# A change to a kernel

A Trainium2 kernel in raw Bass. Each change is traced through the code before it is run; then its result is given, and at the end why.

## The inputs

The reference program's inputs, by name, type and shape:

~~~text
x: float32 [16, 128, 128]
ctx_1024: float32 [16, 128, 128]
g_xattn: float32 [2]
g_ffn: float32 [2]
L0_xattn_w_q: float32 [128, 128]
L0_xattn_b_q: float32 [128]
L0_xattn_w_k: float32 [128, 128]
L0_xattn_b_k: float32 [128]
L0_xattn_w_v: float32 [128, 128]
L0_xattn_b_v: float32 [128]
L0_xattn_w_o: float32 [128, 128]
L0_xattn_b_o: float32 [128]
L0_ffn_gate_w: float32 [128, 64]
L0_ffn_shared_gate_w: float32 [128, 1]
L0_ffn_shared_gate_up_w: float32 [128, 512]
L0_ffn_shared_down_w: float32 [256, 128]
L0_ffn_expert_gate_up_w: float32 [64, 128, 128]
L0_ffn_expert_down_w: float32 [64, 64, 128]
L1_xattn_Wq: float32 [128, 128]
L1_xattn_bq: float32 [128]
L1_xattn_Wk: float32 [128, 128]
L1_xattn_bk: float32 [128]
L1_xattn_Wv: float32 [128, 128]
L1_xattn_bv: float32 [128]
L1_xattn_Wo: float32 [128, 128]
L1_xattn_bo: float32 [128]
L1_ffn_W: float32 [128, 128]
L1_ffn_b: float32 [128]
L1_ffn_V_r: float32 [128, 32]
L1_ffn_C: float32 [128, 32]
~~~

## The kernel

This version passes the check below. Parts that the changes do not touch are left out, as marked.

~~~python
from contextlib import ExitStack
import numpy as np
import concourse.bass as bass
from concourse import mybir
F32 = mybir.dt.float32
F16 = mybir.dt.float16
BF16 = mybir.dt.bfloat16
I32 = mybir.dt.int32
I16 = mybir.dt.int16
ALU = mybir.AluOpType
ACT = mybir.ActivationFunctionType
AXX = mybir.AxisListType.X
P = 128
NB = 16
D = 128
# ... lines 16 to 20 left out
EXPERTS, TOPK, CAP = 64, 8, 64
FE = 64
FS = 256
SLOTS = EXPERTS * CAP
EG = 16
NG = EXPERTS // EG
DIG = 8
# ... lines 28 to 34 stand in the diff
    p = np.arange(P)
    c[:, C_ID:C_ID + P] = np.eye(P)
    c[:, C_TRI:C_TRI + P] = p[:, None] < p[None, :]
# ... lines 38 to 44 stand in the diff
def program(nc, x, ctx, consts, wqkvo, bcol, brow, gates, gate_w, sgu, sdown, egu, edown,
            ffn_wt, ffn_vt, ffn_ct, out):
    with ExitStack() as es:
        def sb(name, shape, dt=F32):
            return es.enter_context(nc.sbuf_tensor(name, shape, dt))
        def sem(name):
            return es.enter_context(nc.semaphore(name))
        bank = [es.enter_context(nc.psum_tensor(f"bank{i}", [P, 512], F32)) for i in range(8)]
        table = nc.dram_tensor("token_table", (T + 1, ROW), F32).ap()
        parts = nc.dram_tensor("expert_parts", (T * TOPK, D), F32).ap()
        X = sb("X", [P, NB, D])
        CON = sb("CON", [P, NCONST])
        W = sb("W", [P, 2, 4, D])
        BC = sb("BC", [P, 2, 3])
        WV = [W[:, layer, 2, :] for layer in range(2)]
        WV_slots = [bass.AP(v.tensor, v.offset + 16, [v.ap[0], [32, J], [-16, 2], [1, 16]]) for v in WV]
        NBO = 3 * D
# ... lines 62 to 72 left out
        DIGS = sb("DIGS", [P, NG, DIG, EG], I16)
        ident = CON[:, C_ID:C_ID + P]
# ... lines 75 to 77 left out
        HL = sb("HL", [P, 2, 2, P], F16)
        SEL = sb("SEL", [P, 2, 2, G, P], F16)
        QS = sb("QS", [P, 2, G, P], F16)
        STORE_A = sb("STORE_A", [P, 2048])
        STORE_B = sb("STORE_B", [P, 2048])
        KS = sb("KS", [P, 2, G, P], F16)
        VM = sb("VM", [P, 2, G, D])
        VM_p = VM[:, :, :, :].rearrange("p b g d -> p b (g d)")
        VM_blocks = [bass.AP(v.tensor, v.offset, [v.ap[0], [32, J], [D + DH, G], [1, DH]]) for v in (VM_p[:, 0, :], VM_p[:, 1, :])]
        NM = sb("NM", [P, G, J], BF16)
# ... lines 88 to 90 left out
        CT_den = bass.AP(CT_v.tensor, CT_v.offset - 16, [CT_v.ap[0], [64, 4], [48, 2], [1, 2]])
# ... lines 92 to 95 left out
        MV = sb("MV", [P, NB, 2])
        MV_now = sb("MV_now", [P, 2])
        RS3 = sb("RS3", [P, NB, 1])
        RS = RS3[:, :, 0]
        VE = sb("VE", [P, NB])
        TB = sb("TB", [P, NB, ROW])
        XNT = sb("XNT", [P, T])
# ... lines 103 to 109 stand in the diff
        LM = sb("LM", [P, NB, EXPERTS])
        MASK = sb("MASK", [P, NB, EXPERTS], BF16)
        POS = ROUTE[:, 1, :, :]
        COUNT = ROUTE[:, 2, :, :]
        SLOT3 = ROUTE[:, 3, :, :].rearrange("p n e -> p (n e)").bitcast(I16).rearrange("p (w n e) -> p w n e", w=2, n=NB)
        SLOT, HI = SLOT3[:, 0, :, :], SLOT3[:, 1, :, :]
        LOW = sb("LOW", [P, NB, EXPERTS], I16)
        TOP = sb("TOP", [P, NB, 8])
        SUMS = sb("SUMS", [P, NB])
# ... lines 119 to 135 stand in the diff
        SH = sb("SH", [P, 4, D])
        PART = YS[:, 0:4 * TOPK, :].rearrange("p (b k) d -> p b (k d)", b=4)
        HALF = H1[:, :]
        QUARTER = TG[:, 0:256]
        YSUM = sb("YSUM", [P, 2, D])
        STATS_T = sb("STATS_T", [P, 2, 6])
        MV_T = sb("MV_T", [P, 2, 2])
        VAR_T = sb("VAR_T", [P, 2, 1])
        RS_T = sb("RS_T", [P, 2, 1])
        minus_half = sb("minus_half", [P, NB])
        FIRST = sb("FIRST", [1, 1])
        NTOP = sb("NTOP", [P, NB])
        TOPX = sb("TOPX", [P, NB, TOPK])
        ZERO = PART[:, 0, :]
        WF = sb("WF", [P, D])
# ... lines 151 to 157 stand in the diff
        ld_w0, sel_zero, vm_zero, sel_set = sem("ld_w0"), sem("sel_zero"), sem("vm_zero"), sem("sel_set")
        cx_in = [sem("cx_in0"), sem("cx_in1")]
        const_set, dve_set, bias_mm, bias_set = sem("const_set"), sem("dve_set"), sem("bias_mm"), sem("bias_set")
        gates_done = sem("gates_done")
        max_mm, max_got, score_mm, exp_done, pv_mm = (sem(n) for n in ("max_mm", "max_got", "score_mm", "exp_done", "pv_mm"))
        xn_done, tr_mm, xc_done = sem("xn_done"), sem("tr_mm"), sem("xc_done")
        qk_mm, hi_done, split_done = sem("qk_mm"), sem("hi_done"), sem("split_done")
        qs_mm, q_stacked = sem("qs_mm"), sem("q_stacked")
        ks_mm, k_stacked = sem("ks_mm"), sem("k_stacked")
        v_mm, v_done = sem("v_mm"), sem("v_done")
        recip_done, ctx_done, o_mm, x_done, stat_done, mv_done = (
            sem(n) for n in ("recip_done", "ctx_done", "o_mm", "x_done", "stat_done", "mv_done"))
        ctx_turned, ctx_scaled = sem("ctx_turned"), sem("ctx_scaled")
        aggr_done = sem("aggr_done")
        zero_set, zero_st = sem("zero_set"), sem("zero_st")
        e_var, e_rs, e_xn, e_tr, e_xt = (sem(n) for n in ("e_var", "e_rs", "e_xn", "e_tr", "e_xt"))
        m_lg, m_lgc, m_top, m_exp, m_step, m_mask, m_less, m_inv = (
            sem(n) for n in ("m_lg", "m_lgc", "m_top", "m_exp", "m_step", "m_mask", "m_less", "m_inv"))
# ... lines 176 to 184 stand in the diff
        p_first, p_step, p_sum, p_x, p_stat, p_aggr, p_var, p_rs = (
            sem(n) for n in ("p_first", "p_step", "p_sum", "p_x", "p_stat", "p_aggr", "p_var", "p_rs"))
        f_mm, f_x = sem("f_mm"), sem("f_x")
        f_st = sem("f_st")
        x_v = x.rearrange("(n p) d -> p n d", p=P)
# ... lines 190 to 196 stand in the diff
            if isinstance(value, int) and value <= 0:
                return
            eng.wait_ge(semaphore, value)
        def over_batches(eng, layer, step, peeled=2):
# ... lines 201 to 210 left out
        def _(sp):
            sp.dma_start(X[:, 0:4, :], x_v[:, 0:4, :]).then_inc(ld_x[0], 16)
            sp.dma_start(CON[:, :], consts).then_inc(ld_con, 16)
            def ctx_tile(i, p, B, last):
                wait(sp, tr_mm, B - 1)
                b = i * 2 + p
                sp.dma_start(CXB[:, p, :], ctx_v[b, :, :]).then_inc(cx_in[p], 16)
            for p in range(2):
                ctx_tile(0, p, p, False)
            for m in range(1, 4):
                sp.dma_start(X[:, 4 * m:4 * m + 4, :], x_v[:, 4 * m:4 * m + 4, :]).then_inc(ld_x[m], 16)
            sp.dma_start(GW[:, :], gate_w).then_inc(ld_shared, 16)
            sp.dma_start(SGU[:, :], sgu).then_inc(ld_shared, 16)
            sp.dma_start(SD[:, :, :], sdown.rearrange("(c p) d -> p c d", p=P)).then_inc(ld_shared, 16)
            sp.wait_ge(zero_set, 2)
# ... lines 226 to 232 stand in the diff
                later_loads(b)
            with sp.Fori(1, NB // 2) as i:
                for p in range(2):
                    ctx_tile(i, p, i * 2 + p, False)
                    later_loads(i * 2 + p)
            rows_v = table[1:T + 1, :].rearrange("(n p) r -> p n r", p=P)
            sp.wait_ge(e_xn, 5)
            sp.dma_start(rows_v[:, :, 0:D], TB[:, :, 0:D]).then_inc(m_tabw, 16)
            sp.wait_ge(m_w, 1)
            sp.wait_ge(m_dest, 1)
            sp.dma_start(rows_v[:, :, D:ROW], TB[:, :, D:ROW]).then_inc(m_tabw, 16)
            for p in range(2):
                ctx_tile(0, p, NB + p, False)
            sp.wait_ge(y_st, 16 * CH)
            def parts_tile(i, p, n):
                sp.dma_start(PART[:, p, :], parts_v[i * 2 + p, :, :]).then_inc(p_in[p], 16)
            for n in range(4):
                sp.dma_start(PART[:, n, :], parts_v[n, :, :]).then_inc(p_in[n], 16)
            for p in range(2):
                ctx_tile(1, p, NB + 2 + p, False)
            for p in range(2):
                sp.wait_ge(p_first, p + 1)
# ... lines 255 to 257 left out
            with sp.Fori(3, NB // 2) as i:
                for p in range(2):
                    wait(sp, p_step, i * 4 + (2 * p - 7))
                    parts_tile(i, p, i * 2 + p)
                    ctx_tile(i, p, i * 2 + (NB + p), False)
            for m in range(4):
                sp.wait_ge(f_x, m + 1)
                sp.dma_start(out_v[m], OT[:, m, :, :]).then_inc(f_st, 16)
            sp.wait_ge(f_st, 64)
        @block.gpsimd
        def _(pool):
# ... lines 269 to 271 left out
            pool.memset(ones_b[:, :], 1.0).then_inc(const_set, 1)
# ... lines 273 to 278 left out
                row = 16 * (s < 2) + s % 2
                pool.memset(ones[:, :, :, row:row + 1], 1.0).then_inc(vm_zero, 1)
            pool.wait_ge(p_rs, 1)
# ... lines 282 to 288 stand in the diff
            rsqrt_of_variances(2, 4, 8)
            rsqrt_of_variances(3, 8, NB)
            rsqrt_of_variances(4, 0, 12)
# ... lines 292 to 294 left out
            pool.tensor_tensor(TB[:, :, D + EXPERTS:ROW], COUNT[:, :, :],
                               CON[:, C_TOK8:C_TOK8 + NB].rearrange("p (n o) -> p n o", o=1).to_broadcast([P, NB, EXPERTS]),
                               ALU.add).then_inc(m_dest, 1)
            pool.wait_ge(m_exp, 4)
            pool.wait_ge(m_inv, 1)
            pool.tensor_tensor(TB[:, :, D:D + EXPERTS], LM[:, :, :],
                               SUMS[:, :].rearrange("p (n o) -> p n o", o=1).to_broadcast([P, NB, EXPERTS]),
                               ALU.mult).then_inc(m_w, 1)
            pool.wait_ge(zero_st, 16 * (NB + 1))
            pool.wait_ge(m_tabw, 32)
            for g in range(NG):
                pool.wait_ge(m_idx, 1)
# ... lines 307 to 313 stand in the diff
                    c = g * DIG + s
                    pool.wait_ge(g_ys, 2 * g + s // 4 + 1)
                    pool.indirect_dma_start(parts[:, :], bass.IndirectOffsetOnAxis(ap=DST[:, c:c + 1], axis=0),
                                            YS[:, c, :], None, bounds_check=T * TOPK - 1,
                                            oob_is_err=False).then_inc(y_st, 16)
            def tile_sum(p, n, arrived):
                pool.wait_ge(p_in[p], arrived)
                wait(pool, p_sum, n - 2)
                pool.tensor_tensor(HALF[:, :], PART[:, p, 0:512], PART[:, p, 512:1024], ALU.add).then_inc(p_step, 1)
                pool.wait_ge(p_step, n * 2 - 3)
                pool.tensor_tensor(QUARTER[:, :], HALF[:, 0:256], HALF[:, 256:512], ALU.add).then_inc(p_step, 1)
                pool.wait_ge(p_step, n * 2 - 2)
                wait(pool, p_x, n - 1)
                pool.tensor_tensor(YSUM[:, p % 2, :], QUARTER[:, 0:128], QUARTER[:, 128:256], ALU.add).then_inc(p_sum, 1)
# ... lines 328 to 348 left out
        def _(pe):
# ... lines 350 to 363 left out
            def qk_project(layer, p, B):
                wait(pe, xc_done, B + 1)
                for which in range(2):
                    mm = pe.matmul(bank[7][:, which * D:(which + 1) * D], W[:, layer, which, :],
                                   XC[:, p, which * D:(which + 1) * D], start=True, stop=True)
                mm.then_inc(qk_mm, 1)
            def stack(which, done, o):
                for g in range(G):
                    for part in range(2):
                        mm = pe.matmul(bank[o][:, g * P:(g + 1) * P], SEL[:, which, part, g, :], HL[:, which, part, :],
# ... lines 374 to 387 left out
            def first_max_pass(B):
                wait(pe, q_stacked, B + 1)
                wait(pe, k_stacked, B + 1)
                for c in range(J):
                    for g in range(2):
                        mm = max_matmul(0, g, c)
                        if c == J - 1:
                            mm.then_inc(max_mm, 1)
            def max_and_scores(pm, hm, p, h, B):
                wait(pe, max_got, B * 4 + (2 * h + 2))
                wait(pe, exp_done, B * 4 + 2 * h)
                for c in range(J):
                    for u in range(2):
                        mm = max_matmul(pm, 2 * hm + u, c)
# ... lines 402 to 411 left out
            def subtract_max(p, h, B):
                for g in (2 * h, 2 * h + 1):
                    t = bank[2 + g % 2]
                    for c in range(J):
                        mm = pe.matmul(t[:, c * P:(c + 1) * P], NM[:, g, c:c + 1].to_broadcast([P, P]), negid_b[:, :],
                                       start=False, stop=(c == J - 1), skip_group_check=True)
                    mm.then_inc(score_mm, 1)
            def weighted(p, h, B):
# ... lines 420 to 423 left out
                for g in (2 * h, 2 * h + 1):
                    r, slot = g // 2, (g + 2) % G
                    for j in range(J):
                        mm = pe.matmul(bank[6][32 * j:32 * j + 32, r * P:(r + 1) * P], VM[:, p, slot, 32 * j:32 * j + 32],
# ... lines 428 to 434 left out
            def transposed_tiles(layer, m):
                pe.wait_ge(e_xn, 5 * layer + m + 1)
                wait(pe, e_xt, 4 * layer + m)
                for n in range(4):
                    if 4 * m + n == NB - 1:
                        pe.wait_ge(e_xn, 5 * layer + 5)
                    mm = pe.transpose(bank[4][:, n * P:(n + 1) * P], TB[:, 4 * m + n, 0:D], ident)
                mm.then_inc(e_tr, 1)
            def logits(m):
                pe.wait_ge(ld_shared, 48)
                pe.wait_ge(e_xt, m + 1)
                for n in range(4):
                    t = 4 * m + n
                    mm = pe.matmul(bank[m][:, n * 65:(n + 1) * 65], XNT[:, t * P:(t + 1) * P], GW[:, :],
                                   start=True, stop=True)
                mm.then_inc(m_lg, 1)
            def last_products(m):
                pe.wait_ge(e_xt, 4 + m + 1)
                for n in range(4):
# ... lines 454 to 456 left out
                    mm = pe.matmul(bank[m][:, n * P:(n + 1) * P], ones_b[:, :], B3[:, 2 * D:NBO],
# ... lines 458 to 460 left out
            def attention(layer):
# ... lines 462 to 480 left out
                def step(i, p, B, last):
# ... lines 482 to 484 left out
                    for h in range(2):
# ... lines 486 to 512 left out
                        else:
# ... lines 514 to 526 left out
                            if b == 1 and layer == 0:
                                pe.wait_ge(const_set, 4)
# ... lines 529 to 531 left out
                        elif b != 0:
# ... lines 533 to 535 left out
                o_project(layer, 0, B0 + NB - 2)
                next_products[layer](2)
                o_project(layer, 1, B0 + NB - 1)
# ... lines 539 to 545 stand in the diff
                for n in range(4):
                    for c in range(2):
                        mm = pe.matmul(bank[4][:, n * P:(n + 1) * P], HS[:, c, n * P:(n + 1) * P], SD[:, c, :],
                                       start=(c == 0), stop=(c == 1))
                mm.then_inc(h_dn, 1)
# ... lines 551 to 554 left out
            for t in range(7):
                pe.matmul(bank[6][:, (t + 1) * 64:512], ones_b[:, :], MASK[:, t:t + 1, :].to_broadcast([P, 7 - t, 64]),
# ... lines 557 to 560 left out
            for t in range(8):
                pe.matmul(bank[7][:, :], ones_b[:, :], MASK[:, t:t + 1, :].to_broadcast([P, 8, 64]),
                          start=(t == 0), stop=False)
            logits(3)
            def token_numbers(t):
                pe.wait_ge(m_hot, t + 1)
                for g in range(NG):
                    mm = pe.matmul(bank[5][:, g * P:(g + 1) * P], HOT[:, 0, t, g, :, :],
                                   HOT[:, 1, t, g, :, :], start=(t == 0 and g == 0),
                                   stop=(t == NB - 1), skip_group_check=True)
                return mm
# ... lines 572 to 575 left out
            for t in range(8, 15):
                pe.matmul(bank[7][:, (t - 7) * 64:512], ones_b[:, :], MASK[:, t:t + 1, :].to_broadcast([P, 15 - t, 64]),
                          start=False, stop=False)
            pe.matmul(bank[7][:, :], tri_b[:, :], chosen, start=False, stop=False)
            pe.matmul(bank[7][:, :], off_b[:, :], chosen, start=False, stop=True).then_inc(m_pos, 1)
# ... lines 581 to 625 stand in the diff
            shared_up(0, 1)
            pe.wait_ge(h_act, 1)
            shared_up(1, 0)
            shared_down(0)
            pe.wait_ge(h_sh, 1)
# ... lines 631 to 655 stand in the diff
            pe.wait_ge(h_act, 5)
            shared_down(2)
            shared_up(3, 0)
# ... lines 659 to 665 stand in the diff
            last_products(3)
        @block.scalar
        def _(act):
            act.dma_start(W[:, 0, :, :], wqkvo[:, 0, :, :]).then_inc(ld_w0, 16)
            act.dma_start(BC[:, :, :], bcol).then_inc(ld_w0, 16)
            act.wait_ge(const_set, 1)
            act.activation(FIRST[:, :], ones_b[0:1, 0:1], ACT.Tanh)
            act.dma_start(W[:, 1, :, :], wqkvo[:, 1, :, :]).then_inc(ld_w, 16)
            act.dma_start(GT[:, :], gates.rearrange("(a n) -> a n", a=1).to_broadcast([P, 4])).then_inc(ld_b, 16)
            act.dma_start(BR[:, :], brow.rearrange("(a n) -> a n", a=1).to_broadcast([P, NBO])).then_inc(ld_b, 16)
# ... lines 676 to 678 left out
            def transposed(p, B, o=4):
                wait(act, tr_mm, B + 1)
                wait(act, v_mm, B - 1)
                act.activation(XC[:, p, :], bank[o][:, 0:2 * D], ACT.Copy).then_inc(xc_done, 1)
            def values(p, B, o=5):
                wait(act, v_mm, B + 1)
                wait(act, pv_mm, B * 4 - 4)
                act.activation(VM_blocks[p], bank[o][:, 0:D].rearrange("p (j g d) -> p j g d", j=J, g=G),
                               ACT.Copy).then_inc(v_done, 1)
# ... lines 688 to 762 left out
            def logit_exponentials(m):
                act.wait_ge(m_top, m + 1)
                for t in range(4 * m, 4 * m + 4):
                    ins = act.activation(LM[:, t, :], LG[:, t, :], ACT.Exp, bias=NTOP[:, t:t + 1])
                ins.then_inc(m_exp, 1)
# ... lines 768 to 773 left out
            act.activation(SG[:, :], SG[:, :], ACT.Tanh, scale=0.5).then_inc(m_less, 1)
            for t in range(NB):
# ... lines 776 to 780 left out
                act.wait_ge(m_raw, t + 1)
                act.activation(HOT[:, 1, t, :, :, :], HOT[:, 1, t, :, :, :], ACT.Copy,
                               scale=CON[:, C_TOK + t:C_TOK + t + 1]).then_inc(m_hot, 1)
# ... lines 784 to 821 stand in the diff
            shared_tanh(3, 1)
            attention(1)
            transposed_tiles(1, 3)
        @block.vector
        def _(dve):
            def variances(lo, hi):
                dve.tensor_scalar(VE[:, lo:hi], MV[:, lo:hi, 1], EPS, None, ALU.add).then_inc(e_var, 1)
            def normalised(layer, i, p, B):
                wait(dve, tr_mm, B - 1)
                b = i * 2 + p
                if layer == 0:
                    mean, scale = MV[:, b, 0:1], RS3[:, b, :]
                else:
                    dve.wait_ge(p_rs, B + (2 - NB))
                    mean, scale = MV_T[:, p, 0:1], RS_T[:, p, :]
                dve.tensor_scalar(XN[:, p, :], X[:, b, :], mean, scale, ALU.subtract, ALU.mult).then_inc(xn_done, 1)
            def tile_add(i, p, n):
                wait(dve, p_sum, n - 1)
                b = i * 2 + p
                dve.scalar_tensor_tensor(out=X[:, b, :], in0=YSUM[:, p, :], scalar=1.0, in1=X[:, b, :],
                                         op0=ALU.mult, op1=ALU.add).then_inc(p_x, 1)
# ... lines 843 to 851 left out
            def tile_variance_out(p, n):
                dve.wait_ge(p_aggr, n + 1)
                dve.tensor_scalar(VAR_T[:, p, :], MV_T[:, p, 1:2], EPS, None, ALU.add).then_inc(p_var, 1)
# ... lines 855 to 868 left out
            for p in range(2):
                normalised(0, 0, p, p)
            dve.wait_ge(ld_con, 16)
# ... lines 872 to 879 stand in the diff
                for t in range(2):
                    for which, term in ((0, 2 * t + part), (1, 2 * part + t)):
# ... lines 882 to 887 stand in the diff
                dve.tensor_tensor(WF[:, :], bank[6][:, 2 * D:3 * D], FWT[:, :], ALU.add).then_inc(bias_set, 1)
                dve.tensor_tensor(BR[:, 0:2 * D], bank[6][:, 0:2 * D], BR[:, 0:2 * D], ALU.add).then_inc(bias_set, 1)
            def bias_high_part():
                dve.wait_ge(bias_set, 2)
                dve.tensor_copy(BR_part[:, 0, :], BR[:, :]).then_inc(dve_set, 1)
                dve.wait_ge(dve_set, 3)
                dve.tensor_tensor(BR_rest[:, :], BR[:, :], BR_part[:, 0, :], ALU.subtract).then_inc(dve_set, 1)
            def bias_middle_part():
                dve.wait_ge(dve_set, 4)
                dve.tensor_copy(BR_part[:, 1, :], BR_rest[:, :]).then_inc(dve_set, 1)
            def bias_low_part():
                dve.wait_ge(dve_set, 5)
                dve.tensor_tensor(BR[:, :], BR_rest[:, :], BR_part[:, 1, :], ALU.subtract).then_inc(dve_set, 1)
            def bias_rows():
                dve.wait_ge(const_set, 4)
                dve.tensor_copy(B3[0:1, 0:NBO], BR_part[0:1, 0, :])
                dve.tensor_copy(B3[32:33, 0:NBO], BR_part[32:33, 1, :])
                dve.wait_ge(dve_set, 6)
                dve.tensor_copy(B3[64:65, 0:NBO], BR[64:65, :]).then_inc(bias_set, 1)
            def maxima(g, B):
                wait(dve, score_mm, B * 4 + (g - 3))
                wait(dve, max_mm, B * 4 + (g + 1))
                dve.tensor_reduce(NM[:, g, :], bank[g % 2][:, :].rearrange("p (j k) -> p j k", j=J), AXX,
                                  ALU.max).then_inc(max_got, 1)
            def low_parts(layer, B):
                wait(dve, hi_done, B + 1)
                for which in range(2):
                    ins = dve.scalar_tensor_tensor(out=HL[:, which, 1, :], in0=bank[7][:, which * D:(which + 1) * D],
# ... lines 916 to 950 left out
            def link(ins):
                routing_steps[0] += 1
                ins.then_inc(m_step, 1)
                dve.wait_ge(m_step, routing_steps[0])
            def next_tiles(layer, m):
                dve.wait_ge(e_rs, 3 * layer + max(m - 2, 0) + 4)
                for t in range(4 * m, 4 * m + 4) if m < 3 else range(12, NB - 1) if m == 3 else range(NB - 1, NB):
                    ins = dve.tensor_scalar(TB[:, t, 0:D], X[:, t, :], MV[:, t, 0:1], RS[:, t:t + 1],
                                            ALU.subtract, ALU.mult)
                ins.then_inc(e_xn, 1)
            def best(m):
                c = slice(4 * m, 4 * m + 4)
                dve.wait_ge(m_lgc, m + 1)
                for t in range(4 * m, 4 * m + 4):
                    ins = dve.max(TOP[:, t, :], LG[:, t, :])
                link(ins)
                for t in range(4 * m, 4 * m + 4):
                    ins = dve.match_replace(POS[:, t, :], TOP[:, t, :], LG[:, t, :], -3.0e38)
# ... lines 969 to 1134 left out
            def one_hots(t):
                for w, digit in ((0, HI), (1, LOW)):
                    of_tile = digit[:, t, :].rearrange("p (g o e) -> p g o e", g=NG, o=1)
                    ins = dve.tensor_tensor(HOT[:, w, t, :, :, :], of_tile.to_broadcast([P, NG, DIG, EG]),
                                            DIGS[:, :, :, :], ALU.is_equal)
                ins.then_inc(m_raw, 1)
# ... lines 1141 to 1147 left out
            dve.tensor_tensor_scan(COUNT[:, :, :].rearrange(flat), MASK[:, :, :].rearrange(flat),
                                   MASK[:, :, :].rearrange(flat), 0.0, ALU.add, ALU.bypass).then_inc(m_scan, 1)
            dve.wait_ge(m_less, 1)
            dve.tensor_tensor(TOPX[:, :, :], TOP[:, :, :], TOP[:, :, 0:1].to_broadcast([P, NB, TOPK]),
                              ALU.subtract).then_inc(m_less, 1)
            slots(1)
            for t in range(8, NB):
                one_hots(t)
                if t == 9:
                    dve.wait_ge(m_less, 3)
                    link(dve.tensor_reduce(SUMS[:, :], TOPX[:, :, :], AXX, ALU.add))
                    link(dve.reciprocal(SUMS[:, :], SUMS[:, :]))
# ... lines 1160 to 1178 stand in the diff
                dve.tensor_tensor(SH[:, :, :], bank[4][:, :].rearrange("p (n d) -> p n d", n=4),
                                  SG[:, 4 * m:4 * m + 4].rearrange("p (n o) -> p n o", o=1).to_broadcast([P, 4, D]),
                                  ALU.mult).then_inc(h_sh, 1)
                dve.wait_ge(h_sh, m + 1)
# ... lines 1183 to 1229 stand in the diff
            shared_hidden(3, 0)
            shared_hidden(3, 1)
            shared_out(3)
            attention(1)
            last_out(2)
            last_out(3)
def kernel(x, ctx_1024, g_xattn, g_ffn, L0_xattn_w_q, L0_xattn_b_q, L0_xattn_w_k, L0_xattn_b_k, L0_xattn_w_v,
# ... lines 1237 to 1242 left out
    a = np.asarray
# ... lines 1244 to 1274 left out
~~~

## The check

Each version is built for the chip and then run in the instruction-level simulator with its race detector on. The run must end, and the outputs must be finite and agree with the reference within bounds. A version can fail by a data race, a semaphore race, a deadlock, NaN or inf, wrong values, a read of memory that it has not written, or a refusal by the build. The simulator fills memory that was never written with NaN and refuses most reads of bytes that still belong to an earlier tile.

## Change 1, to the kernel above

~~~diff
--- before.py
+++ after.py
@@ -28,7 +28,7 @@
 CH = NG * DIG
 ROW = 256
 EPS = 1e-5
-C_ID, C_TRI, C_QUAD, C_OWN, C_DIG, C_TOK, C_TOK8 = 0, 128, 256, 260, 276, 284, 300
+C_ID, C_TRI, C_QUAD, C_OWN, C_HIGH, C_TOK, C_TOK8 = 0, 128, 256, 260, 276, 284, 300
 NCONST = 316
 def shape_constants():
     c = np.zeros((P, NCONST), np.float32)
@@ -38,7 +38,7 @@
     for j in range(J):
         c[:, C_QUAD + j] = p // 32 == j
     c[:, C_OWN:C_OWN + EG] = p[:, None] % EG == np.arange(EG)[None, :]
-    c[:, C_DIG:C_DIG + DIG] = np.arange(DIG)
+    c[:, C_HIGH:C_HIGH + DIG] = p[:, None] // EG == np.arange(DIG)[None, :]
     c[:, C_TOK:C_TOK + NB] = p[:, None] + P * np.arange(NB)[None, :] + 1
     c[:, C_TOK8:C_TOK8 + NB] = TOPK * (p[:, None] + P * np.arange(NB)[None, :]) - TOPK * np.arange(NB)[None, :] - 1
     return c
@@ -103,7 +103,7 @@
         GW = sb("GW", [P, EXPERTS + 1])
         SGU = sb("SGU", [P, 2 * FS])
         SD = sb("SD", [P, 2, D])
-        EGU = sb("EGU", [P, EXPERTS, 2 * FE])
+        EGU = sb("EGU", [P, 2, EXPERTS, FE])
         ED = sb("ED", [P, EXPERTS // 2, D])
         ROUTE = sb("ROUTE", [P, 4, NB, EXPERTS])
         LG = ROUTE[:, 0, :, :]
@@ -119,17 +119,15 @@
         SG = sb("SG", [P, NB])
         HOT = BIG[:, :].bitcast(F16).rearrange("p (w n g s e) -> p w n g s e", w=2, n=NB, g=NG, s=DIG)
         GA = BIG[:, :].rearrange("p (c r) -> p c r", r=ROW)
-        IDX = sb("IDX", [P, NG, DIG, EG])
-        IDF = sb("IDF", [P, CH])
+        IDX = sb("IDX", [P, NG, DIG, EG], F16)
+        SPREAD = sb("SPREAD", [P, 200], F16)
         IDI = sb("IDI", [P, CH], I32)
-        OWNP = sb("OWNP", [P, DIG, 2, EG])
         WD = sb("WD", [P, CH, 2])
         DST = sb("DST", [P, CH], I32)
-        XG = STORE_A[:, :].rearrange("p (b s n) -> p b s n", b=2, s=DIG)
+        XG = STORE_A[:, :].rearrange("p (b n) -> p b n", b=2)
         TG = sb("TG", [P, 512])
         H1 = sb("H1", [P, 512])
-        AH = sb("AH", [P, EG // 2, 2, CAP])
-        YT = sb("YT", [P, DIG, DIG, EG // 2, 2])
+        AH = sb("AH", [P, 2, 4, 2, CAP])
         YS = ROUTE[:, :, :, :].rearrange("p a n e -> p (a n e)").rearrange("p (c d) -> p c d", d=D)
         TS_ = STORE_B[:, 0:1024].rearrange("p (c n) -> p c n", c=2)
         HS = STORE_B[:, 1024:2048].rearrange("p (c n) -> p c n", c=2)
@@ -151,7 +149,7 @@
         FWT = sb("FWT", [P, D])
         FVC = sb("FVC", [32, 2, D])
         zrow = sb("zrow", [1, ROW])
-        OT = EGU[:, 0:NB, :].rearrange("p (m n) d -> p m n d", m=4)
+        OT = EGU[:, 0, 0:2 * NB, :].rearrange("p (m n u) f -> p m n (u f)", m=4, u=2)
         ld_con, ld_w, ld_b, ld_moe, ld_ffn = (sem(n) for n in ("ld_con", "ld_w", "ld_b", "ld_moe", "ld_ffn"))
         ld_shared = sem("ld_shared")
         ld_x = [sem(f"ld_x{m}") for m in range(4)]
@@ -176,9 +174,11 @@
         m_scan, m_w, m_dest, m_raw, m_slot = sem("m_scan"), sem("m_w"), sem("m_dest"), sem("m_raw"), sem("m_slot")
         m_pos, m_hot, m_ids, m_idx = sem("m_pos"), sem("m_hot"), sem("m_ids"), sem("m_idx")
         m_tab, m_tabw = sem("m_tab"), sem("m_tabw")
-        g_in = [sem(f"g_in{g}") for g in range(NG)]
-        g_tr, g_xt, g_up, g_tanh, g_h1, g_act, g_dn, g_yt, g_bk, g_ys, g_wd, g_own = (
-            sem(n) for n in ("g_tr", "g_xt", "g_up", "g_tanh", "g_h1", "g_act", "g_dn", "g_yt", "g_bk", "g_ys", "g_wd", "g_own"))
+        spread_zero, spread_set, m_own, m_ids_slots = (
+            sem(n) for n in ("spread_zero", "spread_set", "m_own", "m_ids_slots"))
+        g_in = [sem(f"g_in{q}") for q in range(2 * NG)]
+        g_tr, g_xt, g_gate, g_up, g_tanh, g_h1, g_act, g_dn, g_ys, g_wd = (
+            sem(n) for n in ("g_tr", "g_xt", "g_gate", "g_up", "g_tanh", "g_h1", "g_act", "g_dn", "g_ys", "g_wd"))
         y_st = sem("y_st")
         h_mm, h_tanh, h_h1, h_act, h_dn, h_sh, h_x = (sem(n) for n in ("h_mm", "h_tanh", "h_h1", "h_act", "h_dn", "h_sh", "h_x"))
         p_in = [sem(f"p_in{b}") for b in range(4)]
@@ -190,7 +190,7 @@
         ctx_v = ctx.rearrange("(n p) d -> n p d", p=P)
         out_v = out.rearrange("(m n p) d -> m p n d", p=P, n=4)
         parts_z = parts.rearrange("(b a r) d -> b a (r d)", b=NB, a=P)
-        egu_v = egu.rearrange("(b e) h f -> b h e f", b=NB)
+        egu_v = egu.rearrange("(b e) h (w f) -> b w h e f", b=NB, w=2)
         edown_v = edown.rearrange("(b k u) i h -> b (u i) k h", b=NB, u=2)
         parts_v = parts.rearrange("(n p k) d -> n p (k d)", p=P, k=TOPK)
         def wait(eng, semaphore, value):
@@ -226,7 +226,8 @@
             sp.dma_start(table[0:1, :], zrow[:, :]).then_inc(zero_st, 16)
             def later_loads(b):
                 ne, nk = EXPERTS // NB, EXPERTS // 2 // NB
-                sp.dma_start(EGU[:, bass.ds(b * ne, ne), :], egu_v[b, :, :, :]).then_inc(ld_moe, 16)
+                for w in range(2):
+                    sp.dma_start(EGU[:, w, bass.ds(b * ne, ne), :], egu_v[b, w, :, :, :]).then_inc(ld_moe, 16)
                 sp.dma_start(ED[:, bass.ds(b * nk, nk), :], edown_v[b, :, :, :]).then_inc(ld_moe, 16)
                 sp.dma_start(parts_z[b, :, :], ZERO).then_inc(zero_st, 16)
             for b in range(2):
@@ -282,7 +283,8 @@
             rsqrt_of_variances(1, 0, 4)
             pool.memset(B3[:, :], 0.0).then_inc(const_set, 1)
             pool.memset(zrow[:, :], float(T * TOPK)).then_inc(const_set, 1)
-            pool.memset(AH[:, :, :, :], 0.0).then_inc(const_set, 1)
+            pool.memset(AH[:, :, :, :, :], 0.0).then_inc(const_set, 1)
+            pool.memset(SPREAD[:, :], 0.0).then_inc(spread_zero, 1)
             pool.memset(ZERO, 0.0).then_inc(zero_set, 1)
             pool.wait_ge(const_set, 4)
             pool.memset(zrow[:, 0:D + EXPERTS], 0.0).then_inc(zero_set, 1)
@@ -307,7 +309,7 @@
                 for s in range(DIG):
                     c = g * DIG + s
                     pool.indirect_dma_start(GA[:, c, :], None, table[:, :],
-                                            bass.IndirectOffsetOnAxis(ap=IDI[:, c:c + 1], axis=0)).then_inc(g_in[g], 16)
+                                            bass.IndirectOffsetOnAxis(ap=IDI[:, c:c + 1], axis=0)).then_inc(g_in[c // 4], 16)
             for g in range(NG):
                 pool.wait_ge(g_wd, g + 1)
                 for s in range(DIG):
@@ -539,7 +541,7 @@
             attention(0)
             def shared_up(m, c):
                 for w in range(2):
-                    pe.matmul(bank[4 * c + w][:, :], SGU[:, (2 * w + c) * P:(2 * w + c + 1) * P],
+                    pe.matmul(bank[(0 if m < 2 else 2, 4)[c] + w][:, :], SGU[:, (2 * w + c) * P:(2 * w + c + 1) * P],
                               XNT[:, m * 512:(m + 1) * 512], start=True, stop=True).then_inc(h_mm, 1)
             def shared_down(m):
                 pe.wait_ge(h_act, 2 * m + 2)
@@ -581,45 +583,43 @@
             for t in range(4, NB):
                 mm = token_numbers(t)
             mm.then_inc(m_ids, 1)
-            def expert_in(g):
-                pe.wait_ge(g_in[g], 16 * DIG)
-                for h in range(2):
-                    if g == 1:
-                        pe.wait_ge(g_xt, h + 1)
-                    elif g > 1:
-                        pe.wait_ge(g_ys, 2 * (g - 2) + h + 1)
+            def numbers_by_slot():
+                pe.wait_ge(spread_set, 1)
+                pe.wait_ge(m_slot, 2)
+                pe.wait_ge(m_own, 1)
+                pairs = IDX[:, :, :, :].rearrange("p g s (k u) -> p g s k u", u=2)
+                for u in range(2):
+                    for s in range(DIG):
+                        at = 72 - 64 * u - s
+                        mm = pe.matmul(bank[6][:, 0:CH], SPREAD[:, at:at + P], pairs[:, :, s, :, u],
+                                       start=(u == 0 and s == 0), stop=(u == 1 and s == DIG - 1))
+                mm.then_inc(m_ids_slots, 1)
+            def expert_in(q):
+                h = q % 2
+                pe.wait_ge(g_in[q], 64)
+                wait(pe, g_xt, q - 1)
+                for s in range(4):
+                    mm = pe.transpose(bank[6 + h][:, s * P:(s + 1) * P], GA[:, 4 * q + s, 0:D], ident)
+                mm.then_inc(g_tr, 1)
+            def expert_up(q):
+                h = q % 2
+                pe.wait_ge(g_xt, q + 1)
+                wait(pe, g_act, q - 1)
+                for w in range(2):
                     for s in range(4):
-                        mm = pe.transpose(bank[6 + h][:, s * P:(s + 1) * P], GA[:, g * DIG + 4 * h + s, 0:D], ident)
-                    mm.then_inc(g_tr, 1)
-            def expert_up(g):
-                pe.wait_ge(g_xt, 2 * g + 2)
-                wait(pe, g_act, g)
-                for k in range(EG // 2):
-                    for w in range(2):
-                        for u in range(2):
-                            e = 2 * k + u
-                            mm = pe.matmul(bank[2 + w][64 * u:64 * u + 64, k * CAP:(k + 1) * CAP],
-                                           EGU[:, EG * g + e, w * FE:(w + 1) * FE],
-                                           XG[:, g % 2, :, :].rearrange("p s (a e) -> p s a e", e=EG)[:, :, :, e],
-                                           start=True, stop=True)
-                mm.then_inc(g_up, 1)
-            def expert_down(g):
-                pe.wait_ge(g_act, g + 1)
-                wait(pe, g_yt, g)
-                for k in range(EG // 2):
-                    mm = pe.matmul(bank[k // 4][:, k % 4 * P:(k % 4 + 1) * P], ED[:, g * (EG // 2) + k, :],
-                                   AH[:, k, :, :], start=True, stop=True)
+                        k = 4 * q + s
+                        mm = pe.matmul(bank[2 + 2 * w + h][:, s * P:(s + 1) * P], EGU[:, w, 2 * k:2 * k + 2, :].rearrange("p u f -> p (u f)"),
+                                       XG[:, h, s * P:(s + 1) * P], start=True, stop=True)
+                    mm.then_inc((g_gate, g_up)[w], 1)
+            def expert_down(q):
+                h = q % 2
+                pe.wait_ge(g_act, q + 1)
+                wait(pe, g_ys, q - 1)
+                for s in range(4):
+                    mm = pe.matmul(bank[h][:, s * P:(s + 1) * P], AH[:, h, s, :, :], ED[:, 4 * q + s, :],
+                                   start=True, stop=True)
                 mm.then_inc(g_dn, 1)
-            def expert_back(g):
-                pe.wait_ge(g_yt, g + 1)
-                pe.wait_ge(g_xt, (4, 6, 8, 8)[g])
-                for h in range(2):
-                    if g == 3:
-                        pe.wait_ge(g_ys, 4 + h + 1)
-                    for s in range(4):
-                        mm = pe.transpose(bank[6 + h][:, s * P:(s + 1) * P],
-                                          YT[:, 4 * h + s, :, :, :].rearrange("p a k u -> p (a k u)"), ident)
-                    mm.then_inc(g_bk, 1)
+            numbers_by_slot()
             pe.wait_ge(m_lgc, 4)
             shared_up(0, 0)
             pe.wait_ge(m_idx, 1)
@@ -631,25 +631,19 @@
             shared_up(1, 1)
             shared_down(1)
             pe.wait_ge(m_slot, 2)
-            pe.wait_ge(ld_moe, 32 * NB)
+            pe.wait_ge(ld_moe, 48 * NB)
             expert_in(0)
-            expert_up(0)
             expert_in(1)
-            pe.wait_ge(h_act, 3)
-            expert_down(0)
-            expert_up(1)
-            expert_back(0)
-            expert_in(2)
-            expert_down(1)
-            expert_up(2)
-            expert_back(1)
-            expert_in(3)
-            expert_down(2)
-            expert_up(3)
-            expert_back(2)
-            expert_down(3)
-            expert_back(3)
-            pe.wait_ge(g_yt, NG)
+            pe.wait_ge(h_act, 4)
+            pe.wait_ge(h_sh, 2)
+            for q in range(2 * NG):
+                expert_up(q)
+                if q > 0:
+                    expert_down(q - 1)
+                if q + 2 < 2 * NG:
+                    expert_in(q + 2)
+            expert_down(2 * NG - 1)
+            pe.wait_ge(g_act, 2 * NG)
             shared_up(2, 0)
             pe.wait_ge(h_sh, 2)
             shared_up(2, 1)
@@ -659,7 +653,6 @@
             pe.wait_ge(h_sh, 3)
             shared_up(3, 1)
             shared_down(3)
-            pe.wait_ge(g_xt, 2 * NG)
             pe.wait_ge(g_ys, 2 * NG)
             attention(1)
             transposed_tiles(1, 3)
@@ -784,38 +777,24 @@
             def shared_tanh(m, c):
                 act.wait_ge(h_mm, 4 * m + 2 * c + 1)
                 wait(act, h_h1, 2 * (m - 1) + c + 1)
-                act.activation(TS_[:, c, :], bank[4 * c][:, :], ACT.Tanh, scale=0.5).then_inc(h_tanh, 1)
-            def expert_in(g):
-                for h in range(2):
-                    act.wait_ge(g_tr, 2 * g + h + 1)
-                    wait(act, g_up, g - 1)
-                    act.activation(XG[:, g % 2, 4 * h:4 * h + 4, :],
-                                   bank[6 + h][:, :].rearrange("p (s n) -> p s n", s=4), ACT.Copy).then_inc(g_xt, 1)
-            def expert_tanh(g):
-                act.wait_ge(g_up, g + 1)
-                wait(act, g_h1, g)
-                act.activation(TG[:, :], bank[2][:, :], ACT.Tanh, scale=0.5).then_inc(g_tanh, 1)
-            def expert_out(g):
-                act.wait_ge(g_dn, g + 1)
-                wait(act, g_bk, 2 * g)
-                for b in range(2):
-                    ins = act.activation(YT[:, :, :, :, :].rearrange("p s a k u -> p (s a) k u")[:, :, 4 * b:4 * b + 4, :],
-                                         bank[b][:, :].rearrange("p (k u n) -> p n k u", k=4, u=2), ACT.Copy)
-                ins.then_inc(g_yt, 1)
+                act.activation(TS_[:, c, :], bank[(0 if m < 2 else 2, 4)[c]][:, :], ACT.Tanh, scale=0.5).then_inc(h_tanh, 1)
+            def expert_in(q):
+                h = q % 2
+                act.wait_ge(g_tr, q + 1)
+                wait(act, g_up, q - 1)
+                act.activation(XG[:, h, 0:512], bank[6 + h][:, :], ACT.Copy).then_inc(g_xt, 1)
+            def expert_tanh(q):
+                act.wait_ge(g_gate, q + 1)
+                wait(act, g_h1, q)
+                act.activation(TG[:, :], bank[2 + q % 2][:, :], ACT.Tanh, scale=0.5).then_inc(g_tanh, 1)
             for m, c in ((0, 0), (0, 1), (1, 0), (1, 1)):
                 shared_tanh(m, c)
             expert_in(0)
-            expert_tanh(0)
             expert_in(1)
-            expert_out(0)
-            expert_tanh(1)
-            expert_in(2)
-            expert_out(1)
-            expert_tanh(2)
-            expert_in(3)
-            expert_out(2)
-            expert_tanh(3)
-            expert_out(3)
+            for q in range(2 * NG):
+                expert_tanh(q)
+                if q + 2 < 2 * NG:
+                    expert_in(q + 2)
             shared_tanh(2, 0)
             shared_tanh(2, 1)
             shared_tanh(3, 0)
@@ -872,8 +851,9 @@
             dve.tensor_scalar(negid_b[:, :], ident, -1.0, None, ALU.mult).then_inc(dve_set, 1)
             dve.tensor_copy(tri_b[:, :], CON[:, C_TRI:C_TRI + P])
             dve.tensor_scalar(off_b[:, :], ident, -float(CAP), None, ALU.mult)
-            dve.tensor_copy(DIGS[:, :, :, :], CON[:, C_DIG:C_DIG + DIG].rearrange("p (g s o) -> p g s o", g=1, o=1)
-                            .to_broadcast([P, NG, DIG, EG])).then_inc(dve_set, 1)
+            for s in range(DIG):
+                ins = dve.memset(DIGS[:, :, s, :], s)
+            ins.then_inc(dve_set, 1)
             dve.wait_ge(sel_zero, 1)
             rows = ident.rearrange("p (g j d) -> p g j d", j=J, g=G)
             for part in range(2):
@@ -882,6 +862,9 @@
                         out_rows = SEL[:, which, part, :, :].rearrange("p g (j t d) -> p g j t d", j=J, t=4)
                         ins = dve.tensor_copy(out_rows[:, :, :, term, :], rows)
             ins.then_inc(sel_set, 1)
+            dve.wait_ge(spread_zero, 1)
+            high = SPREAD[:, 72:72 + DIG * DIG].rearrange("p (h l) -> p h l", l=DIG)[:, :, 0]
+            dve.tensor_copy(high, CON[:, C_HIGH:C_HIGH + DIG]).then_inc(spread_set, 1)
             def output_biases():
                 dve.wait_ge(bias_mm, 1)
                 dve.wait_ge(ld_b, 32)
@@ -1160,19 +1143,20 @@
                     dve.tensor_scalar(SUMS[:, :], SUMS[:, :], TH[:, 2:3], 0.5, ALU.mult, ALU.mult).then_inc(m_inv, 1)
             dve.wait_ge(m_ids, 1)
             own = CON[:, C_OWN:C_OWN + EG]
-            link(dve.tensor_tensor(IDX[:, :, :, :], bank[5][:, :].rearrange("p (g s e) -> p g s e", g=NG, s=DIG),
-                                   own.rearrange("p (o u e) -> p o u e", o=1, u=1).to_broadcast([P, NG, DIG, EG]), ALU.mult))
-            link(dve.tensor_reduce(IDF[:, :].rearrange("p (g s) -> p g s", g=NG), IDX[:, :, :, :], AXX, ALU.add))
-            dve.tensor_copy(IDI[:, :], IDF[:, :]).then_inc(m_idx, 1)
+            dve.tensor_tensor(IDX[:, :, :, :], bank[5][:, :].rearrange("p (g s e) -> p g s e", g=NG, s=DIG),
+                              own.rearrange("p (o u e) -> p o u e", o=1, u=1).to_broadcast([P, NG, DIG, EG]),
+                              ALU.mult).then_inc(m_own, 1)
+            dve.wait_ge(m_ids_slots, 1)
+            dve.tensor_copy(IDI[:, :], bank[6][:, 0:CH]).then_inc(m_idx, 1)
             link(dve.tensor_scalar(SG[:, :], SG[:, :], 0.25, 0.25, ALU.mult, ALU.add))
             def shared_hidden(m, c):
                 dve.wait_ge(h_tanh, 2 * m + c + 1)
                 dve.wait_ge(h_mm, 4 * m + 2 * c + 2)
                 wait(dve, h_dn, m)
-                dve.scalar_tensor_tensor(out=HS[:, c, :], in0=TS_[:, c, :], scalar=1.0, in1=bank[4 * c][:, :],
+                dve.scalar_tensor_tensor(out=HS[:, c, :], in0=TS_[:, c, :], scalar=1.0, in1=bank[(0 if m < 2 else 2, 4)[c]][:, :],
                                          op0=ALU.add, op1=ALU.mult).then_inc(h_h1, 1)
                 dve.wait_ge(h_h1, 2 * m + c + 1)
-                dve.tensor_tensor(HS[:, c, :], HS[:, c, :], bank[4 * c + 1][:, :], ALU.mult).then_inc(h_act, 1)
+                dve.tensor_tensor(HS[:, c, :], HS[:, c, :], bank[(0 if m < 2 else 2, 4)[c] + 1][:, :], ALU.mult).then_inc(h_act, 1)
             def shared_out(m):
                 dve.wait_ge(h_dn, m + 1)
                 wait(dve, h_x, m)
@@ -1183,47 +1167,44 @@
                 dve.scalar_tensor_tensor(out=X[:, 4 * m:4 * m + 4, :], in0=SH[:, :, :], scalar=TH[:, 2:3],
                                          in1=X[:, 4 * m:4 * m + 4, :], op0=ALU.mult, op1=ALU.add).then_inc(h_x, 1)
             def slot_data(g):
-                dve.wait_ge(g_in[g], 16 * DIG)
-                mine = GA[:, g * DIG:(g + 1) * DIG, D:ROW].rearrange("p s (w e) -> p s w e", w=2)[:, :, :, EG * g:EG * g + EG]
-                link(dve.tensor_tensor(OWNP[:, :, :, :], mine,
-                                       own.rearrange("p (o u e) -> p o u e", o=1, u=1).to_broadcast([P, DIG, 2, EG]), ALU.mult))
-                link(dve.tensor_reduce(WD[:, g * DIG:(g + 1) * DIG, :], OWNP[:, :, :, :], AXX, ALU.add))
+                for q in (2 * g, 2 * g + 1):
+                    dve.wait_ge(g_in[q], 64)
+                for u in range(2):
+                    rows = GA[64 * u:64 * u + 64, g * DIG:(g + 1) * DIG, D:ROW]
+                    mine = bass.AP(rows.tensor, rows.offset + 1 * (EG * g + u), [rows.ap[0], [ROW + 2, DIG], [EXPERTS, 2]])
+                    ins = dve.tensor_copy(WD[64 * u:64 * u + 64, g * DIG:(g + 1) * DIG, :], mine)
+                link(ins)
                 dve.tensor_copy(DST[:, g * DIG:(g + 1) * DIG], WD[:, g * DIG:(g + 1) * DIG, 1]).then_inc(g_wd, 1)
-            def expert_hidden(g):
-                dve.wait_ge(g_tanh, g + 1)
-                dve.scalar_tensor_tensor(out=H1[:, :], in0=TG[:, :], scalar=1.0, in1=bank[2][:, :],
+            def expert_hidden(q):
+                h = q % 2
+                dve.wait_ge(g_tanh, q + 1)
+                dve.scalar_tensor_tensor(out=H1[:, :], in0=TG[:, :], scalar=1.0, in1=bank[2 + h][:, :],
                                          op0=ALU.add, op1=ALU.mult).then_inc(g_h1, 1)
-                dve.wait_ge(g_h1, g + 1)
-                wait(dve, g_dn, g)
+                dve.wait_ge(g_h1, q + 1)
+                dve.wait_ge(g_up, q + 1)
+                wait(dve, g_dn, q - 1)
                 for u in range(2):
-                    r = slice(64 * u, 64 * u + 64)
-                    ins = dve.tensor_tensor(AH[r, :, u, :], H1[r, :].rearrange("p (k n) -> p k n", k=EG // 2),
-                                            bank[3][r, :].rearrange("p (k n) -> p k n", k=EG // 2), ALU.mult)
+                    r, c = slice(64 * u, 64 * u + 64), slice(64 * u, 64 * u + CAP)
+                    ins = dve.tensor_tensor(AH[r, h, :, u, :], H1[r, :].rearrange("p (k n) -> p k n", k=4)[:, :, c],
+                                            bank[4 + h][r, :].rearrange("p (k n) -> p k n", k=4)[:, :, c], ALU.mult)
                 ins.then_inc(g_act, 1)
-            def weighted_outputs(g):
-                for h in range(2):
-                    dve.wait_ge(g_bk, 2 * g + h + 1)
-                    c = g * DIG + 4 * h
-                    dve.tensor_tensor(YS[:, c:c + 4, :], bank[6 + h][:, :].rearrange("p (s d) -> p s d", s=4),
-                                      WD[:, c:c + 4, 0:1].to_broadcast([P, 4, D]), ALU.mult).then_inc(g_ys, 1)
+            def weighted_outputs(q):
+                dve.wait_ge(g_dn, q + 1)
+                dve.tensor_tensor(YS[:, 4 * q:4 * q + 4, :], bank[q % 2][:, :].rearrange("p (s d) -> p s d", s=4),
+                                  WD[:, 4 * q:4 * q + 4, 0:1].to_broadcast([P, 4, D]), ALU.mult).then_inc(g_ys, 1)
             shared_hidden(0, 0)
             shared_hidden(0, 1)
             shared_hidden(1, 0)
             shared_out(0)
             shared_hidden(1, 1)
             shared_out(1)
-            slot_data(0)
-            expert_hidden(0)
-            slot_data(1)
-            expert_hidden(1)
-            weighted_outputs(0)
-            slot_data(2)
-            expert_hidden(2)
-            weighted_outputs(1)
-            slot_data(3)
-            expert_hidden(3)
-            weighted_outputs(2)
-            weighted_outputs(3)
+            for q in range(2 * NG):
+                if q % 2 == 0:
+                    slot_data(q // 2)
+                expert_hidden(q)
+                if q > 0:
+                    weighted_outputs(q - 1)
+            weighted_outputs(2 * NG - 1)
             shared_hidden(2, 0)
             shared_hidden(2, 1)
             shared_out(2)
~~~

### Trace

1. The diff, in order.
- Constants: C_DIG becomes C_HIGH, the one-hot of p // 16, in CON columns 276:284.
- Buffers: EGU is `[P, 2, 64, 64]`; IDX is F16; SPREAD (200 F16) is new; IDF, OWNP and YT go; XG and AH are reshaped; OT is a new view of EGU.
- Semaphores: spread_zero, spread_set, m_own, m_ids_slots and g_gate are new; g_in has 8 entries; g_yt, g_bk and g_own go.
- SP: EGU loads are split by w. Pool: SPREAD memset, and g_in chosen by c // 4.
- PE: shared_up banks, numbers_by_slot (bank 6), expert_in/up/down by q = 0..7, and no transpose back.
- ACT and DVE: matching loops, DIGS by memset, IDI from bank 6, slot_data by strided copies.

2. Does SPREAD place each number correctly? `high` covers columns 72, 80, ..., 128. The stationary slice starts at `at = 72 - 64 * u - s`: 72 for (0,0), 68 for (0,4), 1 for (1,7). The largest end is 200, the buffer's width. Column m is nonzero only when at + m = 72 + 8h, so m = 64u + 8h + s. Bank 5 has partition (h, e') and column (g, s, e); `own` keeps e' = e. The sum over p // 16 = h is therefore the token of slot 8h + s, expert 16g + 2k + u, at column 8g + k. All 16 matmuls add into the same 32 columns with one start. Numbers reach 2048, exact in fp16; 0/1 factors and fp32 accumulation keep them exact. The placement holds.

3. SPREAD ordering: Pool memset increments spread_zero; DVE waits 1, copies, and increments spread_set; PE waits 1. Could DVE's early wait deadlock with Pool, which first runs `rsqrt_of_variances(1, 0, 4)`? Its body and DVE's first statistics are in left-out lines. The printed `normalised(0, 0, p, p)` reads RS3 before this DVE wait, and the (1, 0, 4) call covers those tiles, so the variances must already have been issued. No cycle is visible.

4. IDX: DVE increments m_own after reading bank 5; PE waits m_own 1 before reading IDX, and later writes bank 5 in shared_up(0, 1). Bank 6 is rewritten after `m_slot` 2. DVE waits m_ids_slots 1, copies to IDI, increments m_idx; PE waits m_idx 1 before expert_in(0) returns to bank 6. GA overlays HOT, but Pool gathers only after m_idx, downstream of m_ids. Closed.

5. Loads: each b makes three ld_moe increments of 16, so 16 trips give 768 = `48 * NB`. The egu view `(w f)` splits gate from up, matching EGU[:, w]. OT takes 32 * 64 = 2048 elements = 4 * 4 * 128, and adjacent pairs merge. Its writes come with the last outputs, after PE has moved past every expert_up. The SBUF change is a reduction: 4096 bytes of YT alone against 400 for SPREAD.

6. Mathematical layout. For c = 4q + s the stationary operand is experts 2c and 2c+1, 128 columns; the moving operand is 128 slots (u', n). The result rows are (u, f). DVE takes rows 64u.. and columns 64u.., so only matching expert and slot pairs enter AH[r, h, :, u, :]. The other halves of AH come from Pool's memset (const_set 4, which PE waits on in the first attention). AH as stationary gives rows 64u + n, and ED partitions are (u i). YS[:, c, :] therefore lands in the same slot partition as IDI and DST. Correct for c = 0, 13 and 31.

7. slot_data(g): for half u, the base is D + 16g + u from column 8g of GA, step 258 per column. Column s reads r = D + 16g + 2s + u; step 64 adds the destination. For g = 3, s = 7, u = 1 it is D + 63 and D + 127 = 255, inside ROW. Empty slots gather table row 0, with weight 0 and destination T * TOPK, out of bounds and dropped. Partitions start at 0 or 64 through `rows.offset`; no later dimension steps partitions. Both g_in semaphores reach 64 first (4 gathers of 16). The link waits on the second copy; could the first be unfinished? The Trainium skill's TensorE page calls VectorE's queue strict FIFO, and the wait covers the last copy behind the first. Closed.

8. Bank handoff, q = 0, 1. expert_up uses 2+h and 4+h. Logits left banks 2 and 3 by m_lgc 4; shared work left 4 and 5 by h_act 4 and h_sh 2. expert_down uses bank h, left by h_act 4. Banks 6 and 7 were left by m_idx and m_slot 2.

9. Middle trip, q = 4, h = 0. PE expert_in(4) waits g_xt 3, so ACT has emptied bank 6 of q = 2. ACT waits g_tr 5 and g_up 3, so XG half 0 is free. expert_up(4) waits g_xt 5 and g_act 3: DVE has finished banks 2 and 4, and ACT's tanh came before through g_tanh. Tanh(4) waits g_gate 5 and g_h1 4, so TG is free. DVE waits g_up 5 before bank 4 and g_dn 3 before AH half 0. expert_down(4) waits g_act 5 and g_ys 3, so bank 0 is free. PSUM collisions by bank, the Trainium skill's rule, are excluded here.

10. Deadlock? PE issues up(0), in(2), up(1), down(0), in(3), up(2), down(1). ACT issues in(0), in(1), tanh(0), in(2), tanh(1), in(3). in(2) needs g_tr 3 and g_up 1, both ahead of any need for g_xt 3. DVE issues hidden(0), hidden(1), weighted(0); weighted(0) needs g_dn 1, given after g_act 1. Last: down(7) waits g_act 8 and g_ys 6; weighted(5) precedes hidden(7)'s weighted(6). Pool issues all gathers before any scatter, so slot_data(3) never waits on a scatter. No cycle.

11. Scatter waits `2 * g + s // 4 + 1` equal q + 1 in g_ys. YS overlays LG, COUNT and SLOT; their ACT and Pool readers are finished by m_tabw before any gather.

12. Tail: shared_up(2, 0) writes banks 2 and 3 after g_act 8; (2, 1) writes 4 and 5, free by the same wait. ACT and DVE use the same bank expression. The removed g_xt wait is covered by expert_up(7), which needs g_xt 8; g_ys 8 guards banks 0 and 1 before attention(1). HALF and QUARTER reuse H1 and TG only after all scatters.

13. Operand legality: DIGS memset takes small integers into I16; the IDX product has one PSUM input and an SBUF F16 output; SPREAD's odd starts are element-aligned; F16 meets F16 in the matmul. Nothing here is refused.

14. No fault is found. The riskiest new access is the reuse of bank 6 for the slot numbers and then the transposes; `pe.wait_ge(m_idx, 1)` closes it, with `pe.wait_ge(m_slot, 2)` before it. The remaining doubt is in left-out lines. The forecast is a pass.

Verdict before the run: it passes the check (chance of passing: 88 in 100).

### Result

The version failed with a data race.

~~~text
RaceCondition: Single-core race (core 0)
WRITE(H1) without proper synchronization with prior op READ(H1) which is DVE instruction #426, but this WRITE is only synchronized with DVE instructions through #425.
Prior Instruction I-4350 : DVE TensorTensor wait:S[g_up]>=1 out=[dt.float32@AH_set:[[1024, 64], [128, 4], [1, 64]]] in=[dt.float32@H1_set:[[512, 64], [128, 4], [1, 64]], dt.float32@bank4_set:[[512, 64], [128, 4], [1, 64]]] op=AluOpType.mult 
Current Instruction I-4353 : DVE TensorScalarPtr wait:S[g_tanh]>=2 out=[dt.float32@H1_set:[[512, 128], [1, 512]]] in=[dt.float32@TG_set:[[512, 128], [1, 512]], 1, dt.float32@bank3_set:[[512, 128], [1, 512]]] op0=AluOpType.add reverse0=False op1=AluOpType.mult reverse1=False apply_transpose=False is_tensor_scalar_addr=False is_scalar_tensor_tensor=True is_tensor_tensor_scan=False negate_second_output=False  update:S[g_h1]++1
~~~

## Why change 1 failed

Another version passed the same check. Against the failing version:

~~~diff
--- before.py
+++ after.py
@@ -126,14 +126,14 @@
         DST = sb("DST", [P, CH], I32)
         XG = STORE_A[:, :].rearrange("p (b n) -> p b n", b=2)
         TG = sb("TG", [P, 512])
-        H1 = sb("H1", [P, 512])
+        H1 = sb("H1", [P, 2, 512])
         AH = sb("AH", [P, 2, 4, 2, CAP])
         YS = ROUTE[:, :, :, :].rearrange("p a n e -> p (a n e)").rearrange("p (c d) -> p c d", d=D)
         TS_ = STORE_B[:, 0:1024].rearrange("p (c n) -> p c n", c=2)
         HS = STORE_B[:, 1024:2048].rearrange("p (c n) -> p c n", c=2)
         SH = sb("SH", [P, 4, D])
         PART = YS[:, 0:4 * TOPK, :].rearrange("p (b k) d -> p b (k d)", b=4)
-        HALF = H1[:, :]
+        HALF = H1[:, 0, :]
         QUARTER = TG[:, 0:256]
         YSUM = sb("YSUM", [P, 2, D])
         STATS_T = sb("STATS_T", [P, 2, 6])
@@ -1178,14 +1178,15 @@
             def expert_hidden(q):
                 h = q % 2
                 dve.wait_ge(g_tanh, q + 1)
-                dve.scalar_tensor_tensor(out=H1[:, :], in0=TG[:, :], scalar=1.0, in1=bank[2 + h][:, :],
+                wait(dve, g_act, q - 1)
+                dve.scalar_tensor_tensor(out=H1[:, h, :], in0=TG[:, :], scalar=1.0, in1=bank[2 + h][:, :],
                                          op0=ALU.add, op1=ALU.mult).then_inc(g_h1, 1)
                 dve.wait_ge(g_h1, q + 1)
                 dve.wait_ge(g_up, q + 1)
                 wait(dve, g_dn, q - 1)
                 for u in range(2):
                     r, c = slice(64 * u, 64 * u + 64), slice(64 * u, 64 * u + CAP)
-                    ins = dve.tensor_tensor(AH[r, h, :, u, :], H1[r, :].rearrange("p (k n) -> p k n", k=4)[:, :, c],
+                    ins = dve.tensor_tensor(AH[r, h, :, u, :], H1[r, h, :].rearrange("p (k n) -> p k n", k=4)[:, :, c],
                                             bank[4 + h][r, :].rearrange("p (k n) -> p k n", k=4)[:, :, c], ALU.mult)
                 ins.then_inc(g_act, 1)
             def weighted_outputs(q):
~~~

The message names DVE's write of `H1` in `expert_hidden(1)` (I-4353, `g_tanh` 2) against the read of `H1` by I-4350. That is the u = 0 product of `expert_hidden(0)`: it carries `g_up` 1 and no update.

DVE's waits reach only #425, the `H1` write, through `g_h1` 1. Nothing before the new write waits for `g_act` 1. `expert_tanh(1)` needs `g_gate` 2 and `g_h1` 1, and in `expert_up(1)` the call `wait(pe, g_act, q - 1)` has value 0 and emits nothing.

The old kernel also had one `H1`. There `wait(pe, g_act, g)` stood before up(1), and tanh waited on `g_up`, so `g_tanh` 2 implied `g_act` 1.

The repair gives `H1` two halves and adds `wait(dve, g_act, q - 1)`. Half 0 is rewritten at q = 2, after `g_act` 1. The halves are the cure; `g_tanh` already implied that count, so the added wait makes it explicit.

The rule comes from the message: order within the DVE queue does not count as synchronisation. On a chip, by the Trainium skill's VectorE page (a model), the write is held: its start quadrant 0 differs from quadrant 2 of the u = 1 product just before it. It starts after all earlier Vector work, so only the checker objects. Not run.

The trace in hindsight. Step 9 went wrong by omission. It tested TG, XG, AH and the banks for reuse, but never `H1`, a buffer left single and written by `dve.scalar_tensor_tensor(out=H1[:, :], ...`. Step 10 listed hidden(0) then hidden(1) for deadlock only. Reads of `H1` by one trip were silently taken as finished before the next trip's write because both are on DVE.

The middle trip's own numbers point at the gap. The write at q = 4 needs `g_act` 4 or its equivalent, while step 9 found only `g_act` 3 behind `expert_up(4)`. `g_h1` 4 covers the previous write of `H1`, not the products that read it. At q = 4 the wait inside `link(ins)` of `slot_data(2)`, on a copy issued after those products, happens to cover them. Odd trips have no `slot_data`: q = 5 needs `g_act` 5 and has only `g_act` 4 behind `expert_up(5)`. At q = 1 the required `g_act` 1 is absent altogether.

Step 12 followed `H1` only into its later use as `HALF`. Step 14's claim of no fault falls with this. The recounts in steps 2, 5, 7 and 11 stand, and the repaired version passed with those parts unchanged.

To carry over. When a pipeline is deepened so that a wait moves from the previous trip to the one before it, recount for every buffer still held once which semaphore value proves its last readers done, same-engine readers on DVE included, since this race detector does not accept DVE's queue order by itself.
